# A change to a kernel

A Trainium2 kernel in raw Bass. Each change is traced through the code before it is run; then its result is given, and at the end why.

## The inputs

From the reference program:

~~~python
kernel_name = 'mk_seq_postln_d1_jaxref_r4_8a79c0'
~~~

The reference program's inputs, by name, type and shape:

~~~text
L0_attn_hidden_states: float32 [8, 1024, 256]
L0_attn_w_in: float32 [1024, 256]
L0_attn_w_conv: float32 [512, 1, 4]
L0_attn_w_xproj: float32 [96, 512]
L0_attn_w_dt: float32 [512, 64]
L0_attn_b_dt: float32 [512]
L0_attn_A_log: float32 [512, 16]
L0_attn_D: float32 [512]
L0_attn_w_out: float32 [256, 512]
L0_ffn_W_qkv: float32 [256, 768]
L0_ffn_b_qkv: float32 [768]
L0_ffn_W_gate: float32 [256, 8]
L0_ffn_b_gate: float32 [8]
L0_ffn_W_experts: float32 [8, 256, 256]
L0_ffn_b_experts: float32 [8, 256]
~~~

## The kernel

This version passes the check below. Parts that the changes do not touch are left out, as marked.

~~~python
from contextlib import ExitStack
import concourse.bass as bass
from concourse import mybir
F32 = mybir.dt.float32
BF16 = mybir.dt.bfloat16
F32R = mybir.dt.float32r
F16 = mybir.dt.float16
ALU = mybir.AluOpType
ACT = mybir.ActivationFunctionType
AX = mybir.AxisListType
P = 128
NB = 8
T = 1024
TT = T // P
H = 256
KH = H // P
DIN = 512
M = DIN // P
NS = 16
R = 64
KC = 4
PAD = KC - 1
HALF = 512
HEADS = 16
HD = H // HEADS
E = 8
QR = 3 * HD
QPART = (0, 0, 1)
KPART = (0, 1, 0)
QM = QR + 2
RG = 64
CH = 4
HC = HEADS // CH
# ... lines 34 to 38 left out
XD = R + 2 * NS
QD = 64
# ... lines 41 to 46 left out
TB = 64
# ... lines 48 to 51 left out
VC = 32
EPS = 1e-5
def ds(start, n):
    return bass.ds(start, n)
def layer_norm_stats(dve, stats, ln, chain, value):
    mean_e, mean_o, dev_e, dev_o = (stats[:, :, i] for i in (1, 4, 2, 5))
    dve.tensor_tensor(ln[:, 0, :], mean_e, mean_o, ALU.add).then_inc(chain, 1)
    dve.tensor_tensor(ln[:, 2, :], mean_e, mean_o, ALU.subtract).then_inc(chain, 1)
# ... lines 60 to 67 left out
def mamba_phase(nc, d):
    with ExitStack() as ctx:
        def sb(name, shape, dt=F32):
            return ctx.enter_context(nc.sbuf_tensor(name, shape, dt))
        def sem(name):
            return ctx.enter_context(nc.semaphore(name))
        ps = ctx.enter_context(nc.psum_tensor("ps1", [P, 8, HALF], F32))
# ... lines 75 to 83 left out
        ident = sb("ident1", [P, P])
# ... lines 85 to 88 left out
        xT = sb("xT", [P, KH, T])
        x_nat = sb("x_nat", [P, TT, H])
        hs = sb("hs", [P, M, T])
        s_res = sb("s_res", [P, M, T])
        x_dbl = sb("x_dbl", [XD + 1, T])
        sp_e = sb("sp_e", [P, T])
        sp_w = sb("sp_w", [P, T])
        a_raw = sp_e[:, 0:QN * M * NS].rearrange("p (j m n) -> p j m n", j=QN, m=M)
        delta = sb("delta", [P, T])
# ... lines 98 to 100 left out
        c_rep = sb("c_rep", [P, CR, T])
        rep = sb("rep", [P, 2 * QN, T])
        dA = sb("dA", [P, AR, T])
        z = sb("z", [P, ZR, T])
# ... lines 105 to 176 left out
        LAST_OUT = (6, 7, 2, 3, 4, 5, 0, 1)
# ... lines 178 to 180 left out
        def _(sp):
# ... lines 182 to 196 left out
            def load_c(b, first, last):
                for n in range(first, last):
                    g = n % NG
                    sp.wait_ge(s_zc, b * U + (n * QN + CZ - (CR - 1) * QN))
                    for q in range(QS):
                        sp.dma_start(c_rep[q * QD:(q + 1) * QD, n % CR, :],
                                     d["c"][b:b + 1, g * QS + q, :].broadcast_to([QD, T])).then_inc(s_cr[n % CR], 16)
# ... lines 204 to 251 left out
            for r in range(2):
                sp.dma_start(eye[r * TB:(r + 1) * TB, :], d["ident"][0:TB, 0:TB]).then_inc(s_w, 16)
            sp.dma_start(ident[:, :], d["ident"]).then_inc(s_w, 16)
# ... lines 255 to 270 left out
        def _(pool):
            pool.sem_inc(s_zc, CZ)
# ... lines 273 to 281 left out
            for m in range(M):
                pool.tensor_scalar(d_diag[:, m, :], ident[:, :], d_col[:, m:m + 1], None, ALU.mult).then_inc(s_const, 1)
            def first_conv():
# ... lines 285 to 287 left out
                for j in range(KC):
                    tap = tap_t if j else hs[:, m, :]
                    weight = w_conv[:, m, PAD - j:PAD - j + 1].broadcast_to([P, T - j])
                    mult = pool.tensor_tensor(tap[:, 0:T - j], h_raw[:, 0:T - j], weight, ALU.mult)
                    if j:
                        mult.then_inc(s_cvp, 1)
                        pool.wait_ge(s_cvp, 2 * j - 1)
                        pool.tensor_tensor(hs[:, m, j:T], hs[:, m, j:T], tap[:, 0:T - j], ALU.add).then_inc(s_cvp if j < KC - 1 else s_cvpd, 1)
# ... lines 296 to 309 left out
        def _(pe):
            pe.sem_inc(s_y, ZR // QN)
            pe.sem_inc(s_dbx, 1)
            def in_proj(w, src, col, bank, half, then):
                for k in range(KH):
                    mm = pe.matmul(ps[:, bank + half, :], w[:, k, col * P:(col + 1) * P],
                                   src[:, k, half * HALF:(half + 1) * HALF], start=(k == 0), stop=(k == KH - 1))
                if half == 1:
                    mm.then_inc(then, 1)
            def dt_half(m, bank, half):
                return pe.matmul(ps[:, bank + half, :], w_dt[:, m * P:(m + 1) * P],
                                 x_dbl[:, half * HALF:(half + 1) * HALF], start=True, stop=True)
# ... lines 322 to 324 left out
            def turn_u(b, m, to):
                pe.wait_ge(s_u, b * M + (m + 1))
                for i in range(NI):
                    mm = pe.transpose(ps[:, 2 * to + i // 4, (i % 4) * P:(i % 4 + 1) * P], sp_w[:, i * P:(i + 1) * P], ident[:, :])
                mm.then_inc(s_tr, 1)
            def turn_b(bank):
                rows = slice(R, R + NS)
                for i in range(NI):
                    for r in range(2):
                        t = r * HALF + i * TB
                        mm = pe.matmul(ps[r * TB:(r + 1) * TB, bank, i * NS:(i + 1) * NS], x_dbl[rows, t:t + TB],
                                       ident[rows, rows], start=True, stop=True)
                mm.then_inc(s_bt, 1)
            def dbx(b, k):
# ... lines 339 to 344 left out
                pe.sem_inc(s_free, 1)
                for i in range(NI):
                    for q in range(QS):
                        for r in range(2):
                            rows = slice(r * TB, (r + 1) * TB)
                            mm = pe.matmul(ps[q * QD:(q + 1) * QD, 2 + 2 * (k % 2) + r, i * TB:(i + 1) * TB],
                                           u_t[rows, i, m * P + j * QD:m * P + (j + 1) * QD],
                                           diag[rows, i, g * QS + q, :], start=True, stop=True)
                mm.then_inc(s_dbx, 1)
            def d_times_hs(m):
                for half in range(2):
                    pe.matmul(ps[:, half, :], d_diag[:, m, :], hs[:, m, half * HALF:(half + 1) * HALF],
                              start=True, stop=False, skip_group_check=True)
            def add(b, grp):
# ... lines 359 to 363 left out
                for half in range(2):
                    for j in range(QN):
                        mm = pe.matmul(ps[j * QD:(j + 1) * QD, half, :], eye[:, :],
                                       z[:, (grp * QN + j) % ZR, half * HALF:(half + 1) * HALF],
                                       start=False, stop=(g == NG - 1), skip_group_check=True)
                mm.then_inc(s_y, 1)
            def out_proj(b, t):
# ... lines 371 to 374 left out
                for m in range(M):
                    mm = pe.matmul(ps[:, 6 + a % 2, (t % 2) * H:(t % 2 + 1) * H],
                                   yg[:, m, t * P:(t + 1) * P], w_out[:, m, :], start=(m == 0), stop=(m == M - 1))
                if t % 2:
                    mm.then_inc(s_o, 1)
            def last_out(t, first, last):
                for m in range(first, last):
                    mm = pe.matmul(ps[:, LAST_OUT[t], 0:H],
                                   yg[:, m, t * P:(t + 1) * P], w_out[:, m, :], start=(m == 0), stop=(m == M - 1), skip_group_check=True)
                if last == M and t % 2:
                    mm.then_inc(s_o, 1)
            def x_proj(c, n, m):
                pe.wait_ge(s_hs, c * M + (n + 1))
                for half in range(2):
                    mm = pe.matmul(ps[0:XD, 6 + half, :], w_xp[:, m, :], hs[:, m, half * HALF:(half + 1) * HALF],
                                   start=(n == 0), stop=(n == M - 1))
                if n == M - 1:
                    mm.then_inc(s_xp, 1)
# ... lines 393 to 528 left out
        def _(act):
            act.wait_ge(s_w, WEIGHTS)
            for q in range(QS):
                rows = slice(q * QD, (q + 1) * QD)
                for m in range(M):
                    act.activation(a_rep[rows, m, :, :], a_raw[rows, :, m, :].rearrange("p j (g q) -> p j g q", q=QS)[:, :, :, q],
                                   ACT.Exp).then_inc(s_a, 1)
            act.sem_inc(s_da, AR)
            act.wait_ge(s_const, CONSTS)
            act.wait_ge(s_a, QS * M)
            act.activation(a_rep[:, :, :, :], a_rep[:, :, :, :], ACT.Copy, scale=-1.0).then_inc(s_a, 1)
# ... lines 540 to 558 left out
            def take_u(b, m):
                act.wait_ge(s_tr, b * M + (m + 1))
                act.activation(u_t[:, :, m * P:(m + 1) * P], pair(XP if b * M + m else Y).rearrange("p (i c) -> p i c", c=P),
                               ACT.Copy).then_inc(s_ut, 1)
            def take_b(c, bank):
                act.wait_ge(s_bt, c + 1)
                act.activation(b_t[:, :], ps[:, bank, 0:NI * NS], ACT.Copy).then_inc(s_bc, 1)
            def take_x_dbl(c):
                act.wait_ge(s_xp, c + 1)
                act.activation(x_dbl[0:XD, :], pair(XP)[0:XD, :], ACT.Copy).then_inc(s_xd, 1)
# ... lines 569 to 578 left out
            def take_raw(c, m):
# ... lines 580 to 587 left out
                act.activation(raw[m % 2], pair(XP), ACT.Copy).then_inc(s_he, 1)
                act.activation(delta[:, :] if m == M - 1 else hs[:, m, :], pair(XP), ACT.Copy,
# ... lines 590 to 601 left out
            def ln_out(b, first, last):
# ... lines 603 to 605 left out
                for t in range(first, last):
                    act.wait_ge(s_xc, b * TT + (t + 1))
                    act.activation(x_nat[:, t, :], x_nat[:, t, :], ACT.Copy, scale=rstd[:, t:t + 1]).then_inc(s_x1, 1)
            def prologue():
                act.wait_ge(s_ih, 2)
                act.activation(h_raw, pair(IN), ACT.Copy).then_inc(s_hp, 1)
# ... lines 612 to 693 left out
        def _(dve):
            dve.sem_inc(s_z, SZ)
            dve.sem_inc(s_yg, 1)
            dve.wait_ge(s_wc, 16)
            def first_conv(n):
# ... lines 699 to 702 left out
                for back in range(1, KC):
                    dve.wait_ge(s_cv, n * (KC - 1) + back)
                    dve.scalar_tensor_tensor(out=hs[:, m, back:T], in0=src[:, 0:T - back], scalar=w_conv[:, m, PAD - back:PAD - back + 1],
                                             in1=hs[:, m, back:T], op0=ALU.mult, op1=ALU.add)\
                       .then_inc(s_cv if back < KC - 1 else s_cvd, 1)
            def conv(c, m, back):
# ... lines 709 to 714 left out
                dve.scalar_tensor_tensor(out=to[:, back:T], in0=raw[m % 2][:, 0:T - back], scalar=w_conv[:, m, PAD - back:PAD - back + 1],
                                         in1=to[:, back:T], op0=ALU.mult, op1=ALU.add).then_inc(s_kv if back < KC - 1 else s_kd, 1)
            def log_error(b, m):
                dve.wait_ge(s_one, b * M + (m + 1))
                dve.scalar_tensor_tensor(out=sp_e[:, :], in0=sp_w[:, :], scalar=-1.0, in1=sp_e[:, :],
                                         op0=ALU.add, op1=ALU.subtract).then_inc(s_spc, 1)
            def relu_less_error(b, m):
                at = b * M + m
                dve.wait_ge(s_spc, at * 2 + 1)
                dve.scalar_tensor_tensor(out=sp_e[:, :], in0=pair(XP if at else IN), scalar=0.0, in1=sp_e[:, :],
                                         op0=ALU.max, op1=ALU.subtract).then_inc(s_spc, 1)
# ... lines 726 to 753 left out
            def make_diag(c, part):
                dve.wait_ge(s_bc, c + 1)
                first, last = part * 4, (part + 1) * 4
                turned = b_t[:, :].rearrange("p (i n) -> p i n", n=NS)
                dve.tensor_tensor(diag[:, :, first:last, :],
                                  eye[:, :].unsqueeze(1).unsqueeze(1).broadcast_to([P, NI, 4, TB]),
                                  turned[:, :, first:last].unsqueeze(3).broadcast_to([P, NI, 4, TB]), ALU.mult).then_inc(s_dg, 1)
# ... lines 761 to 848 left out
            for part in range(4):
                make_diag(0, part)
# ... lines 851 to 857 left out
def attention_phase(nc, d):
    with ExitStack() as ctx:
        def sb(name, shape, dt=F32):
            return ctx.enter_context(nc.sbuf_tensor(name, shape, dt))
        def sem(name):
            return ctx.enter_context(nc.semaphore(name))
        ps = ctx.enter_context(nc.psum_tensor("ps2", [P, 8, HALF], F32))
        def pair(i):
            return ps[:, 2 * i:2 * i + 2, :].rearrange("p a b -> p (a b)")
        GV = H + E
        QUARTERS = P // VC
        w_qk = sb("w_qk", [P, 2, KH, 2 * H], F16)
        w_vg = sb("w_vg", [P, 2, KH, GV], F16)
        w_e = sb("w_e", [P, 2, KH, E * H], F16)
# ... lines 872 to 874 left out
        ident = sb("ident2", [P, P])
        low = sb("low", [P, E, E])
        eps_col = sb("eps_col2", [P, 1])
        x_in = sb("x_in", [P, TT, H])
        acc = sb("acc", [P, TT, H])
        x1T = sb("x1T", [P, 2, KH, T], F16)
        qk_parts = sb("qk_parts", [P, 2, 2, T], F16)
        q_st = sb("q_st", [P, HEADS, T], F16)
        k_st = sb("k_st", [P, HEADS, T], F16)
        v_all = sb("v_all", [P, TT, H])
        v_h = sb("v_h", [P, TT, VC])
        gate = sb("gate", [P, TT, E])
        g_one = sb("g_one", [P, 3, TT])
        comb_wide = sb("comb", [P, TT, VC])
        comb = comb_wide[:, :, 0:E]
# ... lines 890 to 898 stand in the diff
        scaled = sq_e[:, 0:4, :].rearrange("p (s e) n -> p s e n", s=2)
        diag_b = sb("diag_b", [P, 2 * KH, P])
        b_row = sb("b_row", [P, 2 * H])
        b_col = sb("b_col", [P, 2 * KH])
        k_one = sb("k_one", [2, T], F16)
        sum_qk = sb("sum_qk", [P, KH, 2 * HEADS])
        r_qk = sb("r_qk", [P, 2, 2 * HEADS])
        e_scale = sb("e_scale", [P, HEADS])
        sum_w = sb("sum_w", [P, KH, 2 + E])
        r_w = sb("r_w", [P, 2, 2 + E])
        probs = sb("probs", [P, TT, T])
        g_cmp = probs[:, 0, :].rearrange("p (s t e f) -> p s t e f", s=2, t=TT, e=E)
        combT = probs[:, 1, 0:2 * P]
# ... lines 912 to 914 left out
        o_sb = sb("o_sb", [P, T // QUARTERS])
# ... lines 916 to 960 left out
        s_cbs = sem("combine_rescaled")
        s_cbt = sem("combine_transposed")
        s_cbe = sem("combT_ready")
        s_ex = sem("expert_pair_done")
        s_es = sem("expert_first_added")
        s_ea = sem("expert_pair_added")
        s_ec = sem("expert_pair_scaled")
        s_pa = sem("scaled_expert_added")
        s_fa = sem("expert_sums_joined")
        s_eb = sem("expert_bias_done")
        s_eba = sem("expert_bias_added")
        s_sc = sem("scores_ready")
# ... lines 973 to 981 stand in the diff
        s_pv = sem("pv_tile_done")
        s_o = sem("o_taken")
        s_ot = sem("o_transposed")
        s_rc = sem("row_sum_inverted")
        s_nm = sem("head_normalised")
        s_on = sem("turned_sums_taken")
        s_at = sem("attention_added")
        s_lns = sem("ln2_step")
        s_mv = sem("mean_var_done2")
        s_lv = sem("log_var_done2")
        s_rs = sem("rstd_done2")
        s_yc = sem("out_tile_centred")
        s_y = sem("out_tile_done")
        s_done = sem("out_stored")
        WEIGHTS = 16 * 7
        CONSTS = 3
        PRE = 2
        LAG = 4
        EU = TT * E // 2
        EARLY = (13, 15, 18, 20, 22, 24, 26, 28)
        LAST = EU - 2
        EBANK = tuple((u + 4) % 8 if u < 8 else 4 + u % 3 if u < LAST else 6 for u in range(EU))
        EPREV = tuple(max((v for v in range(u) if EBANK[v] == EBANK[u]), default=None) for u in range(EU))
        TERMS = tuple((k, w, x) for k in range(KH) for w, x in ((0, 0), (0, 1), (1, 0)))
        RING = (4, 5, 7)
        USERS = []
# ... lines 1008 to 1015 stand in the diff
        def ring_bank(user):
            return RING[SLOT[user] % 3] if user in SLOT else 7
        def turned_sums(h):
            return ps[:, ring_bank(("sums", h, 0)), 0:2 * P].rearrange("p (i j c) -> p i j c", i=2, c=VC)
        block = ctx.enter_context(nc.Block())
        @block.sync
        def _(sp):
            def load_x(b):
                sp.dma_start(x_in[:, :, :], d["x1"][ds(b + 1, 1)].rearrange("o (t p) h -> p (o t) h", p=P)).then_inc(s_x, 16)
            sp.dma_start(ident[:, :], d["ident"]).then_inc(s_wq, 16)
            sp.dma_start(raw_qk, d["w_qk"].rearrange("(k p) n -> p k n", p=P)).then_inc(s_wq, 16)
            sp.dma_start(b_qk[:, :], d["b_qk"]).then_inc(s_wq, 16)
            load_x(0)
            sp.dma_start(raw_e, d["w_e"].rearrange("(k p) n -> p k n", p=P)).then_inc(s_we_in, 16)
            sp.dma_start(raw_vg, d["w_vg"].rearrange("(k p) n -> p k n", p=P)).then_inc(s_w, 16)
            for j in range(QUARTERS):
                sp.dma_start(b_e[j * VC:j * VC + E, :], d["b_e"]).then_inc(s_w, 16)
# ... lines 1033 to 1039 stand in the diff
                for i in range(KH):
                    n = pair_of * KH + i
                    sp.wait_ge(s_parts, b * (2 * KH) + (n + 1))
                    sp.dma_start(d["qk"][:, SEQ[n] * P:(SEQ[n] + 1) * P, :].rearrange("c p t -> p c t"),
                                 qk_parts[:, :, n % 2, :]).then_inc(s_qst[n % 2], 16)
                for i in range(KH):
                    sp.wait_ge(s_qst[i], b * (16 * KH) + (16 * pair_of + 32))
                    sp.sem_inc(s_mark, 1)
            def load_stacks(b, c):
                for j in range(3):
                    for g in range(2):
                        for stack, part, first in ((q_st, QPART[j], 0), (k_st, KPART[j], H)):
                            row = first + c * HC * HD
                            sp.dma_start(stack[g * RG + j * HD:g * RG + (j + 1) * HD, c * HC:(c + 1) * HC, :],
# ... lines 1054 to 1065 stand in the diff
            sp.wait_ge(s_const, CONSTS)
            for g in range(2):
                sp.dma_start(k_st[g * RG + QR:g * RG + QM, :, :], k_one[:, :].unsqueeze(1).broadcast_to([2, HEADS, T])).then_inc(s_k1, 16)
            for pair_of in range(2):
                store_parts(0, pair_of)
                load_stacks(0, 2 * pair_of)
                load_stacks(0, 2 * pair_of + 1)
            max_rows(0, 0)
            for b in range(NB - 1):
                max_rows(b, 1)
                sp.wait_ge(s_fa, (b + 1) * TT)
                load_x(b + 1)
                for h in range(2, HEADS):
# ... lines 1079 to 1091 left out
        def _(pool):
            pool.sem_inc(s_pv, TT)
            pool.sem_inc(s_nm, 1)
            pool.sem_inc(s_pa, 4)
            pool.memset(ones[:, :], 1.0)
            pool.memset(tiny[:, :], 1e-30)
            pool.memset(eps_col[:, :], EPS)
            pool.memset(comb_wide[:, :, :], 0.0)
            pool.memset(k_one[:, :], Q_UP).then_inc(s_const, 1)
            pool.memset(v_h[:, :, HD:VC], 0.0).then_inc(s_const, 1)
            pool.wait_ge(s_const, 2)
            pool.memset(v_h[:, :, HD:HD + 1], 1.0).then_inc(s_const, 1)
            def split_max(b, h):
# ... lines 1105 to 1116 stand in the diff
                    done = b * EU + 2 * i + 4
                    pool.wait_ge(s_ec, b * (EU // 2) + (i + 1))
                    if i == 6:
                        pool.wait_ge(s_eba, b * 5 + 3)
                    for e in range(2):
                        pool.wait_ge(s_pa, done + e)
                        pool.tensor_tensor(to, to, scaled[:, i % 2, e, :], ALU.add).then_inc(s_pa, 1)
                for i in range(LAST // 2):
                    add_scaled(i)
                    if i == 10:
                        split_max(b, 0)
                pool.wait_ge(s_ve, (b + 1) * TT)
                def take_v_head(h, first, last):
# ... lines 1130 to 1142 left out
                    take_v_head(h, 0, 5)
                    take_v_head(h, 5, TT)
                    if h == 0:
                        add_scaled(LAST // 2)
                    else:
                        normalise(h - 1)
                normalise(HEADS - 1)
        @block.tensor
        def _(pe):
            pe.wait_ge(s_wq, 16 * 3)
            def head(stack, half, rows, h, first, n):
                return stack[half * RG:half * RG + rows, h, first:first + n]
            def scores(b, h, qt, half):
# ... lines 1156 to 1162 stand in the diff
            def sums_read(b, h):
                pe.wait_ge(s_on, b * HEADS + h + 2)
            def ring_free(b, user):
                n = SLOT[user] - len(RING)
                if n == -3:
                    used(b, LAST - 3)
# ... lines 1169 to 1194 stand in the diff
            def weigh_v(b, h, kt):
                g = b * HEADS + h
                pe.wait_ge(s_p, g * (2 * TT) + (2 * kt + 4))
                if kt in (0, 5):
                    pe.wait_ge(s_vh, g * 2 + (1 + kt // 5))
                if kt == 0:
                    pe.wait_ge(s_o, g + 1)
                if h == 0 and kt == 0:
                    used(b, EU - 1)
                n = T // QUARTERS
                for j in range(QUARTERS):
                    mm = pe.matmul(ps[VC * j:VC * (j + 1), 6, 0:n], v_h[:, kt, :], probs[:, kt, j * n:(j + 1) * n],
                                   start=(kt == 0), stop=(kt == TT - 1), skip_group_check=True)
                mm.then_inc(s_pv, 1)
            def turn_o(b, h):
# ... lines 1210 to 1212 left out
                if h < HEADS - 1:
                    ring_free(b, user)
                else:
                    sums_read(b, h - 1)
                    pe.wait_ge(s_p, (g + 1) * (2 * TT) + 2)
                for i in range(2):
                    mm = pe.transpose(ps[:, ring_bank(user), i * P:(i + 1) * P], o_sb[:, i * P:(i + 1) * P], ident[:, :])
                mm.then_inc(s_ot, 1)
            def turn_x(b, k):
                pe.wait_ge(s_x, (b + 1) * 16)
                pe.wait_ge(s_mx, b * (HEADS * TT) + 2)
                for t in range(TT):
                    mm = pe.transpose(ps[:, 2 * k + t // 4, (t % 4) * P:(t % 4 + 1) * P],
                                      x_in[:, t, k * P:(k + 1) * P], ident[:, :])
                mm.then_inc(s_xt, 1)
            def qk_proj(b, n, half):
# ... lines 1229 to 1232 left out
                    pe.wait_ge(s_parts, b * (2 * KH) + (n - 1))
                for i, (k, w, x) in enumerate(TERMS):
                    mm = pe.matmul(ps[:, 2 * (n % 2) + half, :], w_qk[:, w, k, mt * P:(mt + 1) * P],
                                   x1T[:, x, k, half * HALF:(half + 1) * HALF], start=(i == 0), stop=(i == len(TERMS) - 1))
                if half == 1:
                    mm.then_inc(s_qk, 1)
            def v_proj(b, t):
                if t < 4:
                    pe.wait_ge(s_parts, b * (2 * KH) + (3 + t // 2))
                else:
                    pe.wait_ge(s_ve, b * TT + (t - 3))
                for i, (k, w, x) in enumerate(TERMS):
                    mm = pe.matmul(ps[:, t % 4, 0:GV], x1T[:, x, k, t * P:(t + 1) * P], w_vg[:, w, k, :],
# ... lines 1246 to 1252 stand in the diff
                        if ahead:
                            scores(b, h + PRE, kt, 1 - half)
                    if before and kt < LAG:
                        weigh_v(b, h - 1, TT - LAG + kt)
                    if h == 0 and kt in (0, 2):
# ... lines 1258 to 1265 stand in the diff
                        work(b + 1, *args)
            def heads(b, more):
                pe.wait_ge(s_stk[1], (b + 1) * (12 * 3 * 16))
                if b == 0:
                    pe.wait_ge(s_k1, 2 * 16)
                step(b, 0, False, True, {})
                for h in range(1, HEADS - PRE):
                    step(b, h, True, True, {})
                step(b, HEADS - 2, True, False, {} if not more else
                     {0: [(turn_x, (0,))], 1: [(turn_x, (1,))], 3: [(qk_proj, (0, 0))], 4: [(qk_proj, (0, 1))],
                      5: [(qk_proj, (1, 0))], 6: [(qk_proj, (1, 1))]})
                step(b, HEADS - 1, True, False, {} if not more else
                     {0: [(qk_proj, (2, 0))], 1: [(qk_proj, (2, 1))], 2: [(qk_proj, (3, 0))], 3: [(qk_proj, (3, 1))]})
                for kt in range(TT - LAG, TT):
                    weigh_v(b, HEADS - 1, kt)
# ... lines 1281 to 1284 left out
            def used(b, u):
                pe.wait_ge(s_ec if u % 2 else s_ea, b * (EU // 2) + (u // 2 + 1))
            def expert(b, u):
                t, e2 = u // (E // 2), u % (E // 2)
                if EPREV[u] is not None:
                    used(b, EPREV[u])
                for i, (k, w, x) in enumerate(TERMS):
                    mm = pe.matmul(ps[:, EBANK[u], :], x1T[:, x, k, t * P:(t + 1) * P],
                                   w_e[:, w, k, e2 * 2 * H:(e2 + 1) * 2 * H], start=(i == 0), stop=(i == len(TERMS) - 1))
                mm.then_inc(s_ex, 1)
            def experts(b):
                for t in range(4, TT):
                    v_proj(b, t)
                for t in range(TT):
                    for e2 in range(E // 2):
                        u = t * (E // 2) + e2
                        if u >= LAST:
                            break
                        if u == 3:
                            sums_read(b, -1)
                        if u == 4:
                            pe.wait_ge(s_ve, (b + 1) * TT)
                        if b == 0 and t == 0:
                            pe.wait_ge(s_we, 2 * e2 + 2)
                        expert(b, u)
                        if u in EARLY:
                            unit = 2 * EARLY.index(u)
                            if unit == 0:
                                pe.wait_ge(s_stk[0], (b + 1) * (12 * 16))
# ... lines 1314 to 1321 stand in the diff
                        used(b, 5)
                        for i in range(2):
                            mm = pe.transpose(ps[:, 0, i * P:(i + 1) * P],
                                              comb_wide[:, i * QUARTERS:(i + 1) * QUARTERS, :].rearrange("p j e -> p (j e)"), ident[:, :])
                        mm.then_inc(s_cbt, 1)
                    if t == 2:
                        pe.wait_ge(s_cbe, b + 1)
                        used(b, 6)
                        used(b, 7)
                        for i in range(2):
                            for j in range(QUARTERS):
                                rows = slice(j * VC, j * VC + E)
                                mm = pe.matmul(ps[:, j, i * H:(i + 1) * H], combT[rows, i * P:(i + 1) * P],
                                               b_e[rows, :], start=True, stop=True)
                        mm.then_inc(s_eb, 1)
# ... lines 1337 to 1344 left out
            for n in range(2 * KH):
                for half in range(2):
                    qk_proj(0, n, half)
                if n == 0:
                    pe.wait_ge(s_qs, 14)
                    for mt in range(2 * KH):
                        mm = pe.transpose(ps[:, 7, mt * P:(mt + 1) * P], b_row[:, mt * P:(mt + 1) * P], ident[:, :])
                    mm.then_inc(s_bt, 1)
                if n == 1:
                    pe.wait_ge(s_vs, 4)
                    for k in range(KH):
                        mm = pe.matmul(ps[:, 6, 0:2 + E], ones[:, :], sum_w[:, k, :], start=(k == 0), stop=(k == KH - 1))
                    mm.then_inc(s_vsum, 1)
            pe.wait_ge(s_wv, 2)
            for t in range(4):
                v_proj(0, t)
            experts(0)
            for b in range(NB - 1):
                heads(b, True)
                experts(b + 1)
            heads(NB - 1, False)
# ... lines 1366 to 1372 stand in the diff
            act.preload_act_table(ACT.Ln)
            act.wait_ge(s_const, CONSTS)
            def inv_sqrt(to, chain, done, scale):
                act.activation(to, to, ACT.Ln, scale=scale, bias=tiny[:, :]).then_inc(chain, 1)
                act.wait_ge(chain, done + 1)
                act.activation(to, to, ACT.Exp, scale=-0.5).then_inc(chain, 1)
            act.wait_ge(s_qs, 10)
            inv_sqrt(r_qk[:, 0, :], s_qr, 0, 2.0)
            act.wait_ge(s_we_in, 16)
            act.activation(sq_e[:, :, :], raw_e.rearrange("p k (e n) -> p (k e) n", n=H), ACT.Square).then_inc(s_sqe, 1)
            act.preload_act_table(ACT.Ln)
            act.wait_ge(s_vs, 5)
            inv_sqrt(r_w[:, 0, :], s_vr, 0, 1.0)
            act.wait_ge(s_vi, 3)
            act.activation(w_vg[:, 0, :, 0:H], raw_vg[:, :, 0:H], ACT.Copy, scale=r_w[:, 0, 0:1]).then_inc(s_wa, 1)
            act.activation(w_vg[:, 0, :, H:GV], raw_vg[:, :, H:GV], ACT.Copy, scale=r_w[:, 0, 1:2]).then_inc(s_wa, 1)
            for e in range(E):
                act.activation(w_e[:, 0, :, e * H:(e + 1) * H], raw_e[:, :, e * H:(e + 1) * H], ACT.Copy,
                               scale=r_w[:, 0, 2 + e:3 + e]).then_inc(s_wa, 1)
            def exp_unit(b, h, kt, half):
                g = b * HEADS + h
                act.wait_ge(s_st, g * (2 * TT) + (2 * kt + half + 1))
                act.wait_ge(s_pv, g * TT + (kt + 1))
                act.activation(probs[:, kt, half * HALF:(half + 1) * HALF], ps[:, ring_bank(("probs", h, 2 * kt + half)), :], ACT.Exp,
                               scale=head_scale[h]).then_inc(s_p, 1)
            def take_o(b, h):
                g = b * HEADS + h
                act.wait_ge(s_pv, g * TT + 2 * TT)
                act.wait_ge(s_ot, g + 1)
                act.activation(o_sb[:, :], ps[:, 6, 0:T // QUARTERS], ACT.Copy).then_inc(s_o, 1)
            def take_sums(b, h):
                g = b * HEADS + h
# ... lines 1405 to 1415 stand in the diff
                act.wait_ge(s_pa, b * EU + (2 * i + 2))
                for e in range(2):
# ... lines 1418 to 1424 stand in the diff
                        if h == 0 and kt == 3 and half == 0:
# ... lines 1426 to 1440 stand in the diff
                act.wait_ge(s_mv, b + 1)
                act.activation(rstd[:, :], ln[:, 1, :], ACT.Ln, bias=eps_col[:, :]).then_inc(s_lv, 1)
                act.wait_ge(s_lv, b + 1)
                act.activation(rstd[:, :], rstd[:, :], ACT.Exp, scale=-0.5).then_inc(s_rs, 1)
            def ln_out(b, first, last):
                act.wait_ge(s_rs, b + 1)
                for t in range(first, last):
                    act.activation(att[:, t, :], att[:, t, :], ACT.Identity, bias=ln[:, 0, t:t + 1]).then_inc(s_yc, 1)
                for t in range(first, last):
                    act.wait_ge(s_yc, b * TT + (t + 1))
                    act.activation(att[:, t, :], att[:, t, :], ACT.Copy, scale=rstd[:, t:t + 1]).then_inc(s_y, 1)
            def experts(b, late):
                act.wait_ge(s_gl, b + 1)
                act.activation(gate[:, :, :], gate[:, :, :], ACT.Exp).then_inc(s_ge, 1)
                act.wait_ge(s_cbs, b + 1)
                for u in range(1, LAST, 2):
                    scale_expert(b, u)
                    if u == 7:
                        act.wait_ge(s_cbt, b + 1)
                        act.activation(combT, ps[:, 0, 0:2 * P], ACT.Copy).then_inc(s_cbe, 1)
                    if u == 17 and late is not None:
# ... lines 1462 to 1469 stand in the diff
            for b in range(NB - 1):
                heads(b)
                experts(b + 1, b)
            heads(NB - 1)
            inv_std(NB - 1)
            ln_out(NB - 1, 0, TT)
        @block.vector
        def _(dve):
            dve.sem_inc(s_mx, 2)
            dve.sem_inc(s_ot, 1)
            dve.sem_inc(s_rc, 1)
            dve.wait_ge(s_wq, 16 * 3)
            def take_x(b, k):
# ... lines 1483 to 1485 left out
                dve.scalar_tensor_tensor(out=x1T[:, 1, k, :], in0=pair(k), scalar=X_UP, in1=x1T[:, 0, k, :],
                                         op0=ALU.mult, op1=ALU.subtract).then_inc(s_xte, 1)
            def split_qk(b, n):
# ... lines 1489 to 1493 left out
                dve.scalar_tensor_tensor(out=qk_parts[:, 1, n % 2, :], in0=pair(n % 2), scalar=bias, in1=qk_parts[:, 0, n % 2, :],
                                         op0=ALU.add, op1=ALU.subtract).then_inc(s_parts, 1)
            def take_max(b, h, qt):
                if qt == 0 and b * HEADS + h >= 2:
                    dve.wait_ge(s_ms, (b * HEADS + h - 2) * 2 + 2)
                dve.wait_ge(s_sc, (b * HEADS + h) * TT + (qt + 1))
                dve.tensor_reduce(neg_max[:, h % 2, qt:qt + 1], pair(qt % 2), AX.X, ALU.max, negate=True).then_inc(s_mx, 1)
# ... lines 1501 to 1516 left out
            def step(b, h, before):
                for qt in range(TT):
                    take_max(b, h + PRE, qt)
                    if qt == 0 and not before:
                        add_last_expert(b)
                    if qt == 6 and not before:
                        join(b, TT - 1)
                    if qt == 7 and before:
                        invert_sums(b, h - 1)
            def heads(b, more):
                step(b, 0, False)
                for h in range(1, HEADS - PRE):
                    step(b, h, True)
# ... lines 1530 to 1567 left out
            def experts(b, late):
# ... lines 1569 to 1574 left out
                dve.tensor_tensor(gate[:, :, :], gate[:, :, :], g_one[:, 0, :].unsqueeze(2).broadcast_to([P, TT, E]),
                                  ALU.subtract).then_inc(s_gl, 1)
# ... lines 1577 to 1601 left out
                for t in range(TT):
                    if late is not None and t < 4:
                        add_experts(late, 2 * t, 2 * t + 2)
                    for e2 in range(E // 2):
# ... lines 1606 to 1621 left out
                        if u in EARLY:
                            unit = 2 * EARLY.index(u)
                            if u < EARLY[-1]:
                                take_max(b, unit // TT, unit % TT)
                                take_max(b, unit // TT, unit % TT + 1)
# ... lines 1627 to 1630 left out
                        if u == EARLY[-1]:
                            take_max(b, unit // TT, unit % TT)
                            take_max(b, unit // TT, unit % TT + 1)
# ... lines 1634 to 1652 left out
            for mt in range(2 * KH):
                dve.tensor_scalar(diag_b[:, mt, :], ident[:, :], b_qk[:, mt:mt + 1], None, ALU.mult).then_inc(s_qs, 1)
# ... lines 1655 to 1676 left out
            dve.tensor_tensor(w_qk[:, 1, :, :], raw_qk, w_qk[:, 0, :, :], ALU.subtract).then_inc(s_ws, 1)
# ... lines 1678 to 1706 left out
            for first, last, col in ((0, H, 0), (H, GV, 1)):
                dve.wait_ge(s_wa, col + 1)
                dve.scalar_tensor_tensor(out=w_vg[:, 1, :, first:last], in0=raw_vg[:, :, first:last], scalar=r_w[:, 0, col:col + 1],
                                         in1=w_vg[:, 0, :, first:last], op0=ALU.mult, op1=ALU.subtract).then_inc(s_wv, 1)
            split_qk(0, 3)
            def split_expert(e):
                dve.wait_ge(s_wa, e + 3)
                dve.scalar_tensor_tensor(out=w_e[:, 1, :, e * H:(e + 1) * H], in0=raw_e[:, :, e * H:(e + 1) * H],
                                         scalar=r_w[:, 0, 2 + e:3 + e], in1=w_e[:, 0, :, e * H:(e + 1) * H],
                                         op0=ALU.mult, op1=ALU.subtract).then_inc(s_we, 1)
# ... lines 1717 to 1731 left out
def build(nc, d):
    d["c"] = nc.dram_tensor("c_scratch", (NB, NS, T), F32, kind="Internal").ap()
    d["qk"] = nc.dram_tensor("qk_halves", (2, 2 * KH * P, T), F16, kind="Internal").ap()
    d["x1"] = nc.dram_tensor("x1_rows", (NB + 1, T, H), F32, kind="Internal").ap()
    mamba_phase(nc, d)
    attention_phase(nc, d)
def kernel(**inputs):
# ... lines 1739 to 1752 left out
    arrays = {
        "x": x, "xT": x.transpose(0, 2, 1),
        "w_in": a["L0_attn_w_in"].T, "w_xp": a["L0_attn_w_xproj"].T, "w_dt": a["L0_attn_w_dt"].T,
        "w_out": a["L0_attn_w_out"].T, "w_conv": per_channel(a["L0_attn_w_conv"][:, 0, :]),
        "b_dt": per_channel(a["L0_attn_b_dt"]), "d": per_channel(a["L0_attn_D"]),
        "a_log": per_channel(a["L0_attn_A_log"]),
        "ident": np.eye(P, dtype=np.float32), "row_sel": row_sel.reshape(3 * 2 * NS, 2 * NS, P).astype(ml_dtypes.bfloat16),
        "w_qk": qkv[:, 0:2 * H], "w_vg": np.concatenate([qkv[:, 2 * H:], a["L0_ffn_W_gate"]], axis=1),
        "b_qk": bq[0:2 * H].reshape(2 * KH, P).T, "b_vg": np.concatenate([bq[2 * H:], a["L0_ffn_b_gate"]])[None, :],
# ... lines 1762 to 1766 left out
    for name, v in arrays.items():
        v = np.ascontiguousarray(v)
        maps["in_" + name] = v
        d[name] = nc.dram_tensor("in_" + name, v.shape, mybir.dt.from_np(v.dtype), kind="ExternalInput").ap()
    d["out"] = nc.dram_tensor("out", (NB, T, H), F32, kind="ExternalOutput").ap()
    d["x1"] = nc.dram_tensor("x1_scratch", (NB, T, H), F32, kind="Internal").ap()
    d["qk"] = nc.dram_tensor("qk_scratch", (3, 2 * KH * P, T), BF16, kind="Internal").ap()
# ... lines 1774 to 1776 left out
~~~

## The check

Each version is built for the chip and then run in the instruction-level simulator with its race detector on. The run must end, and the outputs must be finite and agree with the reference within bounds. A version can fail by a data race, a semaphore race, a deadlock, NaN or inf, wrong values, a read of memory that it has not written, or a refusal by the build. The simulator fills memory that was never written with NaN and refuses most reads of bytes that still belong to an earlier tile. The race detector takes semaphore waits and drains, with what follows from them, as order. Queue order serves between TensorE's matmuls and transposes, except in the row-tile case below; on another engine it does not order a compute instruction's write after an earlier compute instruction's read, whatever the distance. It also counts as data races, when nothing orders them, two engines on one PSUM bank and 32-partition quadrant, reads included; two matmuls from different row tiles of one tiling mode into one bank and quadrant; and two Pool instructions in which different Q7 cores both read or both write the same 16 partitions, the cores being counted from each operand's start partition. A wait on an engine's compute instruction covers its earlier compute instructions. Most reads of SBUF or PSUM bytes last written under another tensor's name are refused, padding included.

## Change 1, to the kernel above

~~~diff
--- before.py
+++ after.py
@@ -890,9 +890,7 @@
         comb_s = sb("comb_s", [P, TT, E])
         neg_max = sb("neg_max", [P, 2, TT])
         m_rest = sb("m_rest", [P, TT])
-        m_hi = sb("m_hi", [P, TT], F16)
-        m_parts = sb("m_parts", [P, 2, TT])
-        m_rows = sb("m_rows", [2 * TT, P], F16)
+        m_parts = sb("m_parts", [P, 2, 2, TT], F16)
         ones = sb("ones2", [P, P])
         tiny = sb("tiny", [P, 1])
         sq_e = sb("sq_e", [P, KH * E, H])
@@ -973,9 +971,7 @@
         s_mx = sem("max_done")
         s_ms = sem("max_split_step")
         s_mp = sem("max_parts_done")
-        s_mt = sem("max_transposed")
-        s_mr = sem("max_rows_ready")
-        s_md = sem("max_rows_stacked")
+        s_md = (sem("max_rows_stacked_even"), sem("max_rows_stacked_odd"))
         s_st = sem("scoresT_ready")
         s_p = sem("probs_ready")
         s_vh = sem("v_head_ready")
@@ -1008,8 +1004,6 @@
         for h in range(HEADS):
             for kt in range(TT):
                 USERS += [("probs", h, 2 * kt), ("probs", h, 2 * kt + 1)]
-                if kt == 3 and h < HEADS - 1:
-                    USERS.append(("rows", h + 1, 0))
                 if kt == 5 and h:
                     USERS.append(("sums", h - 1, 0))
         SLOT = {user: n for n, user in enumerate(USERS)}
@@ -1033,7 +1027,6 @@
             sp.dma_start(b_vg[:, :], d["b_vg"].broadcast_to([P, GV])).then_inc(s_w, 16)
             sp.dma_start(low[:, :, :], d["low"]).then_inc(s_w, 16)
             sp.sem_inc(s_done, 16)
-            sp.sem_inc(s_md, 16)
             sp.sem_inc(s_qst[0], 16)
             sp.sem_inc(s_qst[1], 16)
             def store_parts(b, pair_of):
@@ -1054,12 +1047,13 @@
                                          d["qk"][part, row:row + HC * HD, :].rearrange("(h r) t -> r h t", r=HD)
                                          ).then_inc(s_stk[min(c, 1)], 16)
             def max_rows(b, h):
-                sp.wait_ge(s_mr, b * HEADS + h + 2)
+                sp.wait_ge(s_mp, b * HEADS + h + 1)
+                rows = P // 2
                 for part in range(2):
                     for half in range(2):
                         row = half * RG + QR + part
-                        sp.dma_start(q_st[row:row + 1, ds(h, 1), half * HALF:(half + 1) * HALF].rearrange("p o (c q) -> p (o c) q", q=P),
-                                     m_rows[part * TT + half * 4:part * TT + half * 4 + 4, :]).then_inc(s_md, 16)
+                        sp.dma_start(q_st[row:row + 1, h, half * HALF:(half + 1) * HALF].rearrange("p (q c) -> p q c", c=TT),
+                                     m_parts[half * rows:(half + 1) * rows, h % 2, part, :]).then_inc(s_md[h % 2], 16)
             def store_out(b):
                 sp.wait_ge(s_y, (b + 1) * TT)
                 sp.dma_start(d["out"][ds(b, 1)].rearrange("o (t p) h -> p (o t) h", p=P), att[:, :, :]).then_inc(s_done, 16)
@@ -1105,12 +1099,12 @@
                 g = b * HEADS + h
                 down = 1.0 / Q_UP
                 pool.wait_ge(s_mx, g * TT + (TT + 2))
+                if g >= 2:
+                    pool.wait_ge(s_md[g % 2], g // 2 * 64)
                 pool.tensor_scalar(m_rest[:, :], neg_max[:, h % 2, :], down, None, ALU.mult).then_inc(s_ms, 1)
-                pool.tensor_scalar(m_hi[:, :], neg_max[:, h % 2, :], down, None, ALU.mult).then_inc(s_ms, 1)
+                pool.tensor_scalar(m_parts[:, h % 2, 0, :], neg_max[:, h % 2, :], down, None, ALU.mult).then_inc(s_ms, 1)
                 pool.wait_ge(s_ms, g * 2 + 2)
-                pool.wait_ge(s_mr, g + 1)
-                pool.tensor_copy(m_parts[:, 0, :], m_hi[:, :]).then_inc(s_mp, 1)
-                pool.tensor_tensor(m_parts[:, 1, :], m_rest[:, :], m_hi[:, :], ALU.subtract).then_inc(s_mp, 1)
+                pool.tensor_tensor(m_parts[:, h % 2, 1, :], m_rest[:, :], m_parts[:, h % 2, 0, :], ALU.subtract).then_inc(s_mp, 1)
             for b in range(NB):
                 def add_scaled(i):
                     to = x_in[:, i // 2, :]
@@ -1156,7 +1150,7 @@
                 g = b * HEADS + h
                 if half == 1:
                     pe.wait_ge(s_mx, g * TT + (qt + 1))
-                mm = pe.matmul(ps[:, 2 * (qt % 2) + half, :], head(q_st, half, QR, h, qt * P, P),
+                mm = pe.matmul(ps[:, 2 * (qt % 2) + half, :], q_st[half * RG:half * RG + QR, h, qt:T:TT],
                                head(k_st, half, QR, h, half * HALF, HALF), start=True, stop=True)
                 if half == 0:
                     mm.then_inc(s_sc, 1)
@@ -1169,26 +1163,17 @@
                 elif n == -2:
                     used(b, LAST - 2)
                 elif n == -1:
-                    pe.wait_ge(s_mr, b * HEADS + 2)
+                    used(b, 3)
                 else:
                     kind, h, i = USERS[n]
                     if kind == "probs":
                         pe.wait_ge(s_p, (b * HEADS + h) * (2 * TT) + i + 3)
-                    elif kind == "rows":
-                        pe.wait_ge(s_mr, b * HEADS + h + 2)
                     else:
                         sums_read(b, h)
-            def turn_max(b, h):
-                if h:
-                    ring_free(b, ("rows", h, 0))
-                else:
-                    sums_read(b, -1)
-                pe.wait_ge(s_mp, (b * HEADS + h + 1) * 2)
-                pe.transpose(ps[0:2 * TT, ring_bank(("rows", h, 0)), 0:P], m_parts[:, :, :].rearrange("p c t -> p (c t)"), ident[:, :]).then_inc(s_mt, 1)
             def scores_t(b, h, kt, half):
                 g = b * HEADS + h
                 if kt == 0 and half == 0:
-                    pe.wait_ge(s_md, g * 64 + 80)
+                    pe.wait_ge(s_md[g % 2], (g // 2 + 1) * 64)
                 ring_free(b, ("probs", h, 2 * kt + half))
                 pe.matmul(ps[:, ring_bank(("probs", h, 2 * kt + half)), :], head(k_st, half, QM, h, kt * P, P),
                           head(q_st, half, QM, h, half * HALF, HALF), start=True, stop=True).then_inc(s_st, 1)
@@ -1246,7 +1231,6 @@
                                    start=(i == 0), stop=(i == len(TERMS) - 1))
                 mm.then_inc(s_v, 1)
             def step(b, h, before, ahead, front):
-                turned = ahead or h == HEADS - PRE
                 for kt in range(TT):
                     for half in range(2):
                         scores_t(b, h, kt, half)
@@ -1258,8 +1242,6 @@
                         expert(b, LAST + kt // 2)
                     if kt >= LAG:
                         weigh_v(b, h, kt - LAG)
-                    if turned and kt == 3:
-                        turn_max(b, h + 1)
                     if before and kt == 5:
                         turn_o(b, h - 1)
                     for work, args in front.get(kt, ()):
@@ -1314,8 +1296,6 @@
                                 pe.wait_ge(s_eba, (b + 1) * 5)
                             for half in range(4):
                                 scores(b, unit // TT, unit % TT + half // 2, 1 - half % 2)
-                            if unit == TT + 2:
-                                turn_max(b, 0)
                     if t == 1:
                         pe.wait_ge(s_cb, b + 1)
                         used(b, 4)
@@ -1366,7 +1346,6 @@
         @block.scalar
         def _(act):
             act.sem_inc(s_p, 2)
-            act.sem_inc(s_mr, 1)
             act.sem_inc(s_o, 1)
             act.sem_inc(s_on, 1)
             head_scale = [act.alloc_register(f"head_scale{h}") for h in range(HEADS)]
@@ -1405,11 +1384,6 @@
                 act.wait_ge(s_ot, g + 2)
                 act.wait_ge(s_nm, g)
                 act.activation(o_nat[:, h % 2, :, :, :], turned_sums(h)[:, :, :, 0:HD + 1], ACT.Copy).then_inc(s_on, 1)
-            def take_max(b, h):
-                g = b * HEADS + h
-                act.wait_ge(s_mt, g + 1)
-                act.wait_ge(s_md, g * 64 + 16)
-                act.activation(m_rows[:, :], ps[0:2 * TT, ring_bank(("rows", h, 0)), 0:P], ACT.Copy).then_inc(s_mr, 1)
             def scale_expert(b, u):
                 i = u // 2
                 act.wait_ge(s_ex, b * EU + (u + 1))
@@ -1418,7 +1392,7 @@
                     mul = act.activation(scaled[:, i % 2, e, :], ps[:, EBANK[u], e * H:(e + 1) * H], ACT.Copy,
                                          scale=comb_s[:, u // 4, 2 * (u % 4) + e:2 * (u % 4) + e + 1])
                 mul.then_inc(s_ec, 1)
-            def step(b, h, before, turned):
+            def step(b, h, before):
                 for kt in range(TT):
                     for half in range(2):
                         exp_unit(b, h, kt, half)
@@ -1426,15 +1400,13 @@
                             scale_expert(b, EU - 1)
                         if before and kt == LAG - 1 and half == 1:
                             take_o(b, h - 1)
-                        if turned and kt == 4 and half == 0:
-                            take_max(b, h + 1)
                         if before and kt == 6 and half == 0:
                             take_sums(b, h - 1)
             def heads(b):
-                step(b, 0, False, True)
+                step(b, 0, False)
                 for h in range(1, HEADS - 1):
-                    step(b, h, True, True)
-                step(b, HEADS - 1, True, False)
+                    step(b, h, True)
+                step(b, HEADS - 1, True)
                 take_o(b, HEADS - 1)
                 take_sums(b, HEADS - 1)
             def inv_std(b):
@@ -1462,8 +1434,6 @@
                         inv_std(late)
                     if u in (19, 21, 23, 25) and late is not None:
                         ln_out(late, u - 19, u - 17)
-                    if u == 25:
-                        take_max(b, 0)
             act.wait_ge(s_hsc, 1)
             act.load(head_scale, e_scale[0:1, :].bitcast(mybir.dt.int32))
             experts(0, None)
~~~

### Trace

1. The hunks in order.
 - Tensors: `m_hi` and `m_rows` go; `m_parts` becomes F16 [P, 2, 2, TT].
 - Semaphores: `s_mt` and `s_mr` go; `s_md` becomes two, by head parity.
 - `USERS`: the "rows" entries go, so the rotation over banks 4, 5, 7 shifts.
 - SP: the initial `s_md` increment goes; `max_rows` waits on `s_mp` and copies `m_parts` straight into `q_st`.
 - Pool `split_max`: writes `m_parts` with a new wait on `s_md`; one `s_mp` increment per head instead of two.
 - PE: `scores` takes `q_st[..., qt:T:TT]`; `ring_free` at n == -1 waits `used(b, 3)`; `turn_max` and its calls go; `scores_t` waits on the parity semaphore.
 - ACT: the initial `s_mr` increment, `take_max` and its calls go.

2. Does the new query order match the row it is copied to? `qt:T:TT` gives queries qt, qt+8, ..., so partition p of score tile qt holds query 8p+qt. For qt = 7 the last index is 7 + 8·127 = 1023, which makes 128 columns inside T. `neg_max[:, h % 2, qt]` therefore holds that query's value, and `m_parts[p, h % 2, part, c]` belongs to query 8p+c. `max_rows` takes partitions half·64 to half·64+63, with 8 values each, into columns half·512 onwards under "(q c)", so (p, c) lands at column 8p+c. For half = 1, p = 64, c = 0 the column is 512. `scores_t` reads rows of group `half`, columns half·512 to half·512+511, the same ones. The values agree.

3. Are the new operands legal? The DMA is F16 to F16 on SP, so there is no cast. Its shapes are [1, 64, 8] against [64, 8]; both have 512 elements and differ by a unit dim. The old [1, 4, 128] against [4, 128] had the same form in the version that passes. The source takes its partitions from dim 0, and the destination has one partition with its later steps inside the row. The stationary operand steps 8 elements along the free dimension; the Trainium skill allows a column step up to 1,024 elements for the fast weight load. Pool writes only SBUF. The low part was formed in F32 and rounded to F16 by ACT; now it is rounded on the Pool write, so the precision is the same.

4. RAW through `m_parts`. The second `tensor_scalar` writes the high part and increments `s_ms`; `pool.wait_ge(s_ms, g * 2 + 2)` precedes the subtract that reads it and `m_rest`. The subtract raises `s_mp` to g+1. SP waits `s_mp >= b * HEADS + h + 1` = g+1, and that wait covers the earlier Pool writes. For g = 0, 1, 127 the counts are 1, 2, 128. No printed waiter still uses the old factor two. Closed.

5. Is `m_parts` rewritten while a DMA reads it? Slot h % 2 is reused by g+2. `pool.wait_ge(s_md[g % 2], g // 2 * 64)`: for g = 2 it is 64, all four DMAs of head 0; for g = 3 it is 64 on the odd semaphore; for g = 16 it is 512, eight even heads of batch 0. HEADS is even, so h % 2 == g % 2. Closed by that wait.

6. Could different increments satisfy an `s_md` wait? The Trainium skill warns that two DMAs in flight on one semaphore can fill each other's count. Four DMAs of one head share it, but every wait asks for all four: (g//2+1)·64. DMAs of g+2 are issued only after `s_mp` reaches g+3, and that split waited for the full count of g. So heads g and g+2 never overlap on one semaphore, and g+1 uses the other. Without the initial 16, `scores_t` at g = 0 needs 64 and at g = 127 needs 4096. Exact.

7. The DMA writes `q_st` rows 48, 49, 112, 113 of head h; the previous batch's `scores_t` read them. `s_mp` follows `s_mx`, which follows `s_sc` of this batch's scores of head h; those stand after the old `scores_t` on PE, which completes in order. Closed. `scores` reads only QR = 48 rows of each group, so it does not touch the max rows.

8. What did the removed waits protect? `m_rest` has one buffer, and Pool queue order does not order its rewrite by split g after the subtract of g-1. The old chain ran through `turn_max(b, h + 1)` on PE, waiting on `s_mp` before the last scores of head h+2. Is there still a chain? `s_ms` in DVE reaches only g-2, and the new `s_md` wait also names g-2. The remaining candidate is `s_vh`. The Pool head loop's opening lines are left out, but from `take_v_head(h, 0, 5)` to `normalise(HEADS - 1)` it is printed without a split, so the split of h+1 must stand before `take_v_head(h, 0, 5)`. PE at kt = 4 of step h runs `weigh_v(b, h, 0)`, which waits `s_vh >= g * 2 + 1`; that Pool increment covers the earlier subtract of h+1. Scores of head h+2 for qt = 5 to 7 follow on PE, then DVE `take_max`, then `s_mx`, on which split h+2 waits. So it is ordered.

9. The ends of that chain. Split (b, 0) comes after `add_scaled(10)`; `add_scaled(12)` waits `s_pa` for the increments of `add_scaled(11)`, which covers that subtract before split (b, 1). From (b-1, 15) to (b, 0), `take_v_head(14, ...)` follows the split of 15, and PE passed it long before the new batch's scores. Closed.

10. PSUM rings. RING = (4, 5, 7), EU = 32, LAST = 30. Expert 27 is in bank 4 + 27 % 3 = 4, 28 in bank 5, 3 in bank 7. Slots 0, 1, 2 wait for `used` of 27, 28 and 3; `used(b, 3)` is `s_ec >= 16b + 2`, exactly the odd unit 3, read by ACT. Bank 7 formerly also held turned rows of head 0, which no longer exist. Later slots wait for the user three slots earlier: `s_p` with i+3 counts the initial 2, and sums use `s_on`. Issue order on PE (two probs per kt, `turn_o` at kt 5) equals USERS.

11. Batch end: `turn_o` for head 15 waits for every exp and for the sums of 14 before writing bank 7; experts 0 and 1 of the next batch follow it on PE, and u == 3 waits `sums_read(b, -1)`. No bank is left unguarded.

12. Deadlock? At kt 5, `turn_o(h-1)` takes slot s; p(7,0) is slot s+3 and waits for `take_sums`. ACT issues that after `exp_unit(6, 0)`, slot s+1, which needs only slot s-2 freed. Progress holds. Split g waits for DMAs of g-2. Split (b, 2) needs `max_rows(b, 0)`, issued before SP's `s_fa` wait; split (b, 3) needs `max_rows(b, 1)`, also before it. Split (b, 4) needs `max_rows(b, 2)` behind `s_fa`; DVE joins in step 0, and the Pool's last `add_scaled` comes before split (b, 2). No cycle is found.

13. No fault was found. The riskiest access is the rewrite of single-buffered `m_rest`, which lost its old chain and is held by `pe.wait_ge(s_vh, g * 2 + (1 + kt // 5))` before the last scores. The new DMA layout and counts close by arithmetic. The forecast is a pass, with some doubt left for unseen SP and Pool lines.

Verdict before the run: it passes the check (chance of passing: 85 in 100).

### Result

The version passed the check.

## Why change 1 passed

A near version failed with a semaphore race:

~~~text
SemaphoreRace: SP (I-27545) increments semaphore 217:max_rows_stacked from 80 to 96 and is not ordered after PE (I-31322)'s wait for it >= 80, which can be met by SP (I-27540) (incremented it to 32), SP (I-27541) (incremented it to 48), SP (I-27542) (incremented it to 64), SP (I-27543) (incremented it to 80) and also by SP (I-27541) (incremented it to 48), SP (I-27542) (incremented it to 64), SP (I-27543) (incremented it to 80) and this update: on hardware the wait may pass after either.
~~~

From that version to this one:

~~~diff
--- before.py
+++ after.py
@@ -972,5 +972,5 @@
         s_ms = sem("max_split_step")
         s_mp = sem("max_parts_done")
-        s_md = sem("max_rows_stacked")
+        s_md = (sem("max_rows_stacked_even"), sem("max_rows_stacked_odd"))
         s_st = sem("scoresT_ready")
         s_p = sem("probs_ready")
@@ -1028,5 +1028,4 @@
             sp.dma_start(low[:, :, :], d["low"]).then_inc(s_w, 16)
             sp.sem_inc(s_done, 16)
-            sp.sem_inc(s_md, 16)
             sp.sem_inc(s_qst[0], 16)
             sp.sem_inc(s_qst[1], 16)
@@ -1055,5 +1054,5 @@
                         row = half * RG + QR + part
                         sp.dma_start(q_st[row:row + 1, h, half * HALF:(half + 1) * HALF].rearrange("p (q c) -> p q c", c=TT),
-                                     m_parts[half * rows:(half + 1) * rows, h % 2, part, :]).then_inc(s_md, 16)
+                                     m_parts[half * rows:(half + 1) * rows, h % 2, part, :]).then_inc(s_md[h % 2], 16)
             def store_out(b):
                 sp.wait_ge(s_y, (b + 1) * TT)
@@ -1102,5 +1101,5 @@
                 pool.wait_ge(s_mx, g * TT + (TT + 2))
                 if g >= 2:
-                    pool.wait_ge(s_md, (g - 1) * 64 + 16)
+                    pool.wait_ge(s_md[g % 2], g // 2 * 64)
                 pool.tensor_scalar(m_rest[:, :], neg_max[:, h % 2, :], down, None, ALU.mult).then_inc(s_ms, 1)
                 pool.tensor_scalar(m_parts[:, h % 2, 0, :], neg_max[:, h % 2, :], down, None, ALU.mult).then_inc(s_ms, 1)
@@ -1175,5 +1174,5 @@
                 g = b * HEADS + h
                 if kt == 0 and half == 0:
-                    pe.wait_ge(s_md, g * 64 + 80)
+                    pe.wait_ge(s_md[g % 2], (g // 2 + 1) * 64)
                 ring_free(b, ("probs", h, 2 * kt + half))
                 pe.matmul(ps[:, ring_bank(("probs", h, 2 * kt + half)), :], head(k_st, half, QM, h, kt * P, P),
~~~

The place most easily broken is the counting of the row DMAs. `max_rows` now waits only for `s_mp`, and `m_parts` has two slots, so the DMAs of heads g and g+1 may be in flight together.

The near version counted both on one `s_md`. Its message shows it: PE waits for `>= 80`, which is g = 0 in `g * 64 + 80`. The initial 16 plus I-27540 to I-27543 give 80. I-27545, a later SP increment and so likely one of head 1's DMAs, could stand in for I-27540, so the wait could pass with head 0's rows incomplete. The Trainium skill states the rule for DMA: two in flight on one semaphore can fill each other's count, so each in-flight slot needs its own.

This version increments `s_md[h % 2]`, and PE waits `(g // 2 + 1) * 64`, all four DMAs of every head of that parity so far. Heads of one parity cannot overlap: `pool.wait_ge(s_md[g % 2], g // 2 * 64)` holds the split of g+2 until head g's four have landed, and SP issues g+2's DMAs only after that split raises `s_mp`. In the kernel before the change, `act.wait_ge(s_md, g * 64 + 16)` in `take_max`, ahead of the `s_mr` increment that SP awaited, gave the same separation.

On a chip. No chip run of this version is shown, and a pass in the simulator leaves that open.

The trace in hindsight. The forecast was right. Step 6 decided it: "heads g and g+2 never overlap on one semaphore", with full counts 64 at g = 0 and 64·64 = 4096 at g = 127; step 5 supplies the Pool wait it uses. Step 8 rests on the left-out opening of the Pool head loop, and infers from the printed part that the split of h+1 precedes `take_v_head(h, 0, 5)`. Step 12 places SP's and DVE's work partly through left-out lines. The pass settles, for the simulator, the doubts over `m_rest`, the rings and a cycle.

To carry over. When a change lets DMAs of successive items overlap by adding buffer slots, check that each slot has its own semaphore, that waits ask for the full count, and that reuse of a slot waits for it.
